# A change to a kernel

A Trainium2 kernel in Tile for eight cores. Each change is traced through the code before it is run; then its result is given, and at the end why.

## The inputs

From the reference program:

~~~python
kernel_name = 'mk_cond_resid_d2_seqx_r4_6558fc'
~~~

The reference program's inputs, by name, type and shape, before any split over the cores:

~~~text
x: bfloat16 [2, 1024, 256]
cond_256: bfloat16 [2, 64]
L0_cond_q_right: bfloat16 [4, 64]
L0_cond_spectral_gate: bfloat16 [1, 1, 1, 64]
L1_cond_Wq: bfloat16 [256, 256]
L1_cond_Wk: bfloat16 [256, 256]
L1_cond_Wv: bfloat16 [256, 256]
L1_cond_Wo: bfloat16 [256, 256]
L1_cond_g1w: bfloat16 [256, 64]
L1_cond_g1b: bfloat16 [256]
L1_cond_b1w: bfloat16 [256, 64]
L1_cond_b1b: bfloat16 [256]
L1_cond_g2w: bfloat16 [256, 64]
L1_cond_g2b: bfloat16 [256]
L1_cond_b2w: bfloat16 [256, 64]
L1_cond_b2b: bfloat16 [256]
L1_cond_gate_w: bfloat16 [1024, 256]
L1_cond_hid_w: bfloat16 [1024, 256]
L1_cond_out_w: bfloat16 [256, 1024]
~~~

## The kernel

This version passes the check below.

~~~python
import ml_dtypes
import numpy as np
from contextlib import ExitStack
import concourse.bass as bass
from concourse import mybir
from concourse.libnrt import PhysicalAddress
from concourse.replica_groups import get_dma_mask_from_physical, logical_to_physical_core_id
BF = mybir.dt.bfloat16
F32 = mybir.dt.float32
I32 = mybir.dt.int32
ACT = mybir.ActivationFunctionType
OP = mybir.AluOpType
AX = mybir.AxisListType
ET = mybir.EngineType
D_LO, D_HI = 1e-20, 1e30
def input_shard_spec():
    own = ("core_b", "hbm")
    return {
        "x": ("core_a", own, None),
        "L1_cond_gate_w": (own, None),
        "L1_cond_hid_w": (own, None),
        "L1_cond_out_w": (None, own),
    }
C_ID, C_DG, C_EYE, C_MSK, C_SEL = 0, 128, 192, 200, 208
N_SEL = 32
C_END = C_SEL + 2 * N_SEL
def _const_table():
    ls = np.array([[0, -1, -1, -1], [1, 0, -1, 1], [1, 1, 0, -1], [1, -1, 1, 0]], np.float32)
    rx = np.zeros((4, 4, 4), np.float32)
    rx[0] = np.eye(4)
    rx[1] = [[0, -1, 0, 0], [1, 0, 0, 0], [0, 0, 0, 1], [0, 0, -1, 0]]
    rx[2] = [[0, 0, -1, 0], [0, 0, 0, -1], [1, 0, 0, 0], [0, 1, 0, 0]]
    rx[3] = [[0, 0, 0, -1], [0, 0, 1, 0], [0, -1, 0, 0], [1, 0, 0, 0]]
    rx[1:] *= -1.0
    tab = np.zeros((128, C_END), np.float32)
    tab[:, C_ID:C_ID + 128] = np.eye(128)
    eye = np.eye(4)
    for p in range(128):
        jj = p // 64
        tab[p, C_DG + p % 64] = 1.0
        for i in range(4):
            for jt in range(2):
                tab[p, C_EYE + i * 2 + jt] = eye[i, 2 * jt + jj]
        tab[p, C_MSK + p // 16] = 0.25
    for jj in range(2):
        s = tab[:, C_SEL + jj * N_SEL:]
        s[0, 0:16] = eye.reshape(16)
        s[1, 0:16] = ls.reshape(16)
        for i in range(4):
            for jt in range(2):
                s[2 + i, 16 + jt * 4:20 + jt * 4] = rx[i].T[2 * jt + jj]
        s[0, 24] = s[1, 25] = 1.0
        for i in range(4):
            s[2 + i, 28 + i] = 1.0
    return tab
def kernel(tc, ins, outs):
    nc = tc.nc
    x = ins["x"].rearrange("b t d -> (b t) d")
    out = outs[0].rearrange("b t d -> (b t) d")
    W = lambda n: ins["L1_cond_" + n]
    table = nc.inline_tensor(_const_table().astype(ml_dtypes.bfloat16), name="const_table")
    pe, a, v, g, sp = nc.tensor, nc.scalar, nc.vector, nc.gpsimd, nc.sync
    with ExitStack() as es:
        cp = es.enter_context(tc.tile_pool(name="cp", bufs=1))
        wk = es.enter_context(tc.tile_pool(name="wk", bufs=2))
        pp = es.enter_context(tc.tile_pool(name="pp", bufs=7))
        ps = es.enter_context(tc.tile_pool(name="ps", bufs=1, space=bass.MemoryType.PSUM))
        ct = lambda shape, dt, name: cp.tile(shape, dt, name=name)
        wt_ = lambda shape, dt, name: wk.tile(shape, dt, tag=name, name=name)
        ntile = [0]
        def bank(b, nb=1):
            ntile[0] += 1
            return ps.tile([128, 512 * nb], F32, name=f"ps{ntile[0]}", offset=b * 2048)
        landA = ct([128, 8, 256], BF, "landA")
        landB = ct([128, 8, 258], BF, "landB")
        landR = ct([128, 8, 256], BF, "landR")
        v.memset(landB[:, :, 256:257], 1.0)
        KR = ct([128, 3, 512], BF, "KR")
        VR = ct([128, 3, 544], BF, "VR")
        FR = ct([128, 3, 1536], BF, "FR")
        cc = es.enter_context(tc.collective(replica_groups=[list(range(8))],
                                            shared_outs=[landA[:], landB[:], landR[:], KR[:], VR[:], FR[:]], sems=5))
        kvsem, fsem, semA, semB, semR = cc.sems
        main = tc.manual_schedule(engines={ET.PE, ET.Activation, ET.DVE, ET.Pool, ET.SP})
        main.__enter__()
        qn = ct([6, 64], BF, "qn")
        gt = ct([1, 64], BF, "gt")
        tab = ct([128, C_END], BF, "tab")
        xs = ct([128, 2, 256], BF, "xs")
        gw = ct([128, 4, 2, 64], BF, "gw")
        gb = ct([128, 4, 2], BF, "gb")
        tb = ct([128, 64], BF, "tb")
        wn = {n: ct([128, 2, 256], BF, n) for n in ["Wq", "Wk", "Wv", "Wo", "gate_w", "hid_w", "out_w"]}
        qp = lambda n: W(n).rearrange("(q p) d -> p q d", p=128)
        qb = lambda n: W(n).rearrange("(q p) -> p q", p=128)
        sp.dma_start(out=tab[:], in_=table[:, :])
        a.dma_start(out=qn[0:2], in_=ins["cond_256"][:, :])
        sp.dma_start(out=qn[2:6], in_=ins["L0_cond_q_right"][:, :])
        a.dma_start(out=gt[:], in_=ins["L0_cond_spectral_gate"].rearrange("a b c d -> (a b c) d"))
        a.dma_start(out=wn["Wv"][:], in_=qp("Wv"))
        a.preload_act_table_set("natural_log_exp_and_others")
        sp.dma_start(out=xs[:], in_=x.rearrange("(q p) d -> p q d", p=128))
        for i, n in enumerate(["g1", "b1"]):
            g.dma_start(out=gw[:, i], in_=qp(n + "w"))
        sp.dma_start(out=wn["Wq"][:], in_=qp("Wq"))
        sp.dma_start(out=wn["Wk"][:], in_=qp("Wk"))
        bat = sp.snap(sp.partition_id() // 4)
        sp.dma_start(out=tb[:], in_=ins["cond_256"][bass.ds(bat, 1), :].partition_broadcast(128))
        for i, n in enumerate(["g1", "b1"]):
            sp.dma_start(out=gb[:, i], in_=qb(n + "b"))
        for n in ["gate_w", "hid_w", "out_w", "Wo"]:
            sp.dma_start(out=wn[n][:], in_=qp(n))
        for i, n in ((2, "g2"), (3, "b2")):
            sp.dma_start(out=gw[:, i], in_=qp(n + "w"))
            sp.dma_start(out=gb[:, i], in_=qb(n + "b"))
        ident = tab[:, C_ID:C_ID + 128]
        jk = ct([128, 512], BF, "jk")
        VA = ct([128, 544], BF, "VA")
        VAv = VA[:].rearrange("p (k h d) -> p k h d", k=2, h=16)
        v.memset(jk[:], 0.0)
        jones = ct([128, 128], BF, "jones")
        v.memset(jones[:], 1.0)
        mean = ct([128, 128], BF, "mean")
        v.memset(mean[:], 1.0 / 256)
        mhalf = ct([128, 1], F32, "mhalf")
        v.memset(mhalf[:], -0.5)
        v.memset(VAv[:, :, :, 16:17], 1.0)
        epsn = ct([128, 1], F32, "epsn")
        epsq = ct([128, 1], F32, "epsq")
        v.memset(epsn[:], 1e-6)
        v.memset(epsq[:], 1e-8)
        def warm(k, tile, n=512):
            for _ in range(k):
                pe.matmul(tile[:, 0:n], jk[:, 0:128], jk[:, 0:n], start=True, stop=True)
        oJ = bank(7)
        warm(4, oJ)
        mf = ct([128, 8], F32, "mf")
        g.tensor_copy(mf[:], tab[:, C_MSK:C_MSK + 8])
        tq = bank(0)
        for jj in range(2):
            r = slice(64 * jj, 64 * jj + 64)
            pe.matmul(tq[r, 0:N_SEL], qn[:], tab[0:6, C_SEL + jj * N_SEL:C_SEL + (jj + 1) * N_SEL],
                      start=True, stop=True)
        tg = bank(1)
        for jj in range(2):
            r = slice(64 * jj, 64 * jj + 64)
            pe.matmul(tg[r, 0:1], gt[:], jones[0:1, 0:1], start=True, stop=True)
        qs = ct([128, N_SEL], F32, "qs")
        v.tensor_copy(qs[:], tq[:, 0:N_SEL])
        sq = ct([128, 2, 4], F32, "sq")
        q8 = qs[:, 24:32].rearrange("p (a b) -> p a b", a=2)
        v.tensor_mul(sq[:], q8, q8)
        nn = ct([128, 2], F32, "nn")
        lnn = ct([128, 2], F32, "lnn")
        lns = ct([128, 1], F32, "lns")
        rs = ct([128, 1], F32, "rs")
        prod = ct([128, 4, 2, 4], F32, "prod")
        Lb = qs[:, 0:16].rearrange("p (i o k) -> p i o k", i=4, o=1).broadcast_to([128, 4, 2, 4])
        Rb = qs[:, 16:24].rearrange("p (o j k) -> p o j k", o=1, j=2).broadcast_to([128, 4, 2, 4])
        M8 = ct([128, 8], F32, "M8")
        v.tensor_reduce(nn[:], sq[:], AX.X, OP.add)
        a.activation(lnn[:], nn[:], ACT.Ln, bias=epsq[:], accum_out=lns[:])
        a.activation(rs[:], lns[:], ACT.Exp, scale=-0.5)
        v.tensor_tensor(prod[:], Lb, Rb, OP.mult)
        v.tensor_reduce(M8[:].rearrange("p (i j) -> p i j", i=4), prod[:], AX.X, OP.add)
        v.tensor_scalar(M8[:], M8[:], tg[:, 0:1], None, OP.mult)
        M = ct([128, 4, 2], BF, "M")
        v.scalar_tensor_tensor(M[:].rearrange("p i j -> p (i j)"), M8[:], rs[:], tab[:, C_EYE:C_EYE + 8],
                               OP.mult, OP.add)
        A = ct([128, 2, 256], BF, "A")
        A2 = ct([128, 2, 256], BF, "A2")
        dg = tab[:, C_DG:C_DG + 64].rearrange("p (o c) -> p o c", o=1).broadcast_to([128, 4, 64])
        for jt in range(2):
            v.tensor_tensor(A[:, jt].rearrange("p (i c) -> p i c", i=4), dg,
                            M[:, :, jt:jt + 1].broadcast_to([128, 4, 64]), OP.mult)
        gains, gprods, bbs = [], [], []
        def gain_products(s):
            gp = ct([128, 4, 64], F32, f"gprod{s}")
            g.tensor_tensor(gp[:], gw[:, 2 * s:2 * s + 2].rearrange("p a q d -> p (a q) d"),
                            tb[:].rearrange("p (o d) -> p o d", o=1).broadcast_to([128, 4, 64]), OP.mult)
            gprods.append(gp)
        def gain_sums(s):
            gs = ct([128, 4], F32, f"gs{s}")
            v.tensor_reduce(gs[:], gprods[s][:], AX.X, OP.add)
            v.tensor_tensor(gs[:], gs[:], gb[:, 2 * s:2 * s + 2].rearrange("p a q -> p (a q)"), OP.add)
            gains.append(gs)
        gain_products(0)
        def transpose4(src, t16):
            for i in range(2):
                for q in range(2):
                    pe.transpose(t16[:, i * 256 + q * 128:i * 256 + q * 128 + 128],
                                 src[:, q, i * 128:(i + 1) * 128], ident)
        flat = lambda t: t.rearrange("p a b -> p (a b)")
        xT = ct([128, 2, 256], BF, "xT")
        wt = {n: ct([128, 2, 256], BF, n + "T") for n in ["Wq", "Wk", "Wv", "Wo"]}
        FW = ct([128, 3, 512], BF, "FW")
        t = bank(2)[:].bitcast(BF)
        transpose4(xs, t)
        a.copy(flat(xT[:]), t[:, 0:512])
        tqk = bank(3)[:].bitcast(BF)
        transpose4(wn["Wq"], tqk)
        KT = ct([128, 2, 256], BF, "KT")
        Qs = ct([128, 2, 2, 128], BF, "Qs")
        QP = ct([128, 2, 2, 8, 128], BF, "QP")
        xn = ct([128, 2, 256], BF, "xn")
        tsl = [slice(q * 128, (q + 1) * 128) for q in range(2)]
        x1T = [bank(4 + q)[:, 0:256] for q in range(2)]
        tv16 = bank(6)[:].bitcast(BF)
        def mean_square(dst, sqs):
            for i in range(2):
                pe.matmul(dst, mean[:], sqs[:, i * 128:(i + 1) * 128], start=i == 0, stop=i == 1)
        def ln_exp(src, eps, name):
            ln = wt_([128, 128], F32, "ln")
            inv = wt_([128, 128], F32, name)
            a.activation(ln[:], src, ACT.Ln, bias=eps)
            a.activation(inv[:], ln[:], ACT.Exp, scale=-0.5)
            return inv
        for q in range(2):
            for c in range(2):
                for i in range(2):
                    pe.matmul(x1T[q][:, c * 128:(c + 1) * 128], A[:, i, c * 128:(c + 1) * 128], xT[:, i, tsl[q]],
                              start=i == 0, stop=i == 1)
            if q == 0:
                transpose4(wn["Wk"], tqk[:, 512:1024])
        sqs = [wt_([128, 256], BF, "sqs") for q in range(2)]
        for q in range(2):
            a.activation(sqs[q][:], x1T[q], ACT.Square)
        v.tensor_copy(flat(wt["Wq"][:]), tqk[:, 0:512])
        v.tensor_copy(flat(wt["Wk"][:]), tqk[:, 512:1024])
        gain_sums(0)
        bbb = ct([128, 2, 128], BF, "bbb")
        for i in range(2):
            v.tensor_scalar(bbb[:, i], jones[:], gains[0][:, 2 + i:3 + i], None, OP.mult)
        ms = [bank(0)[:, 0:128], bank(1)[:, 0:128]]
        t7 = bank(7)
        mean_square(ms[0], sqs[0])
        mean_square(ms[1], sqs[1])
        inv1 = [ln_exp(ms[q], epsn[:], "inv") for q in range(2)]
        transpose4(wn["Wv"], tv16)
        warm(3, t7, 256)
        a.copy(flat(wt["Wv"][:]), tv16[:, 0:512])
        def own_xn(q):
            for i in range(2):
                v.scalar_tensor_tensor(xn[:, i, tsl[q]], x1T[q][:, i * 128:(i + 1) * 128], gains[0][:, i:i + 1],
                                       inv1[q][:], OP.mult, OP.mult)
        pr = {}
        def bias_proj(nm, c, dst):
            for i in range(2):
                pe.matmul(dst, wt[nm][:, i, c * 128:(c + 1) * 128], bbb[:, i], start=i == 0, stop=False)
        def own_proj(q, nm, c, dst):
            for i in range(2):
                pe.matmul(dst, wt[nm][:, i, c * 128:(c + 1) * 128], xn[:, i, tsl[q]], start=False, stop=i == 1)
        def q_masks(lt, c, hs, eng):
            for h in hs:
                if eng is a:
                    a.activation(QP[:, lt, c, h], Qs[:, lt, c], ACT.Copy, scale=mf[:, h:h + 1])
                else:
                    eng.tensor_scalar(QP[:, lt, c, h], Qs[:, lt, c], tab[:, C_MSK + h:C_MSK + h + 1], None, OP.mult)
        def own_v(q, t):
            for i in range(2):
                pe.matmul(t[:, 0:256], bbb[:, i], wt["Wv"][:, i], start=i == 0, stop=False)
            for i in range(2):
                pe.matmul(t[:, 0:256], xn[:, i, tsl[q]], wt["Wv"][:, i], start=False, stop=i == 1)
        def own_v_out():
            v.tensor_copy(VAv[:, :, :, 0:16], vb[:].rearrange("p (k h d) -> p k h d", k=2, h=16))
        def keys(slot, c, kt):
            if slot == 0:
                return KT[:, c, kt * 128:(kt + 1) * 128]
            return KR[:, slot - 1, c * 256 + kt * 128:c * 256 + kt * 128 + 128]
        def vals(slot, kt, h):
            if slot == 0:
                return VAv[:, kt, h, :]
            return VR[:, slot - 1, kt * 272 + h * 17:kt * 272 + h * 17 + 17]
        def fw(n, s):
            j = ("gate_w", "hid_w", "out_w").index(n)
            return (FW[:, j] if s == 0 else FR[:, s - 1, j * 512:(j + 1) * 512]).rearrange("p (i m) -> p i m", i=2)
        own = [[(0, kt, 0, 0, hf) for kt in range(2) for hf in range(2)] +
               [(0, kt, 0, 1, hf) for hf in range(2) for kt in range(2)],
               [(0, kt, 1, c, hf) for c in range(2) for kt in range(2) for hf in range(2)]]
        rem = [[(s, kt, lt, c, hf) for s in range(1, 4) for kt in range(2) for c in range(2) for hf in range(2)]
               for lt in range(2)]
        EARLY = 6
        units = own[0] + own[1][:EARLY] + rem[0] + own[1][EARLY:] + rem[1]
        sizes = [1, 1, 2, 2, 2] + [3] * 18 + [2]
        tiles, k = [], 0
        for w in sizes:
            tiles.append(units[k:k + w])
            k += w
        n = len(tiles)
        St, Pt, O, ndone = {}, {}, {}, {0: 0, 1: 0}
        tile_of = {u: (i, j) for i, us in enumerate(tiles) for j, u in enumerate(us)}
        def scores(i):
            S = St[i] = bank(3 * (i % 2), len(tiles[i]))
            for j, (s, kt, lt, c, hf) in enumerate(tiles[i]):
                pe.matmul(S[:, j * 512:(j + 1) * 512], keys(s, c, kt),
                          QP[:, lt, c, hf * 4:hf * 4 + 4].rearrange("p h l -> p (h l)"), start=True, stop=True)
        def probs(i):
            w = len(tiles[i]) * 512
            P = Pt[i] = pp.tile([128, 1536], BF, tag="P", name="P")
            a.activation(P[:, 0:w], St.pop(i)[:, 0:w], ACT.Exp)
        def weighted(us):
            for u in us:
                s, kt, lt, c, hf = u
                i, j = tile_of[u]
                if lt not in O:
                    O[lt] = bank(6 + lt)
                for hh in range(4):
                    h = c * 8 + hf * 4 + hh
                    pe.matmul(O[lt][:, h * 17:(h + 1) * 17], Pt[i][:, j * 512 + hh * 128:j * 512 + hh * 128 + 128],
                              vals(s, kt, h), start=ndone[lt] == 0, stop=ndone[lt] == 127)
                    ndone[lt] += 1
        twt = {}
        def weight_tr(nm, t16):
            twt[nm] = t16
            transpose4(wn[nm], t16)
        def weight_out(nm):
            dst = flat(wt["Wo"][:]) if nm == "Wo" else FW[:, ("gate_w", "hid_w", "out_w").index(nm)]
            v.tensor_copy(dst, twt[nm][:, 0:512])
        def arms(engines):
            for arm in tc.SwitchCoreId(engines, n=512):
                r = arm.logical % 8
                yield arm, r, lambda d: logical_to_physical_core_id(
                    (arm.logical - r + d) % 128, arm.node_id_4, trn_type="TRN2")
        def send_to_batch(pairs, sem):
            for arm, r, phys in arms([ET.Pool]):
                for s in range(1, 4):
                    dst = phys(r // 4 * 4 + (r + s) % 4)
                    pa = PhysicalAddress.from_phys(dst, node_id=arm.node_id_4)
                    mask = get_dma_mask_from_physical(arm.pa.phys, dst)
                    for src, land_ in pairs:
                        cc.remote_dma(land_[:, 3 - s], src, remote_sem=sem, pid=pa.pnc, routing_id=pa.rid,
                                      dma_engine_mask=mask)
        OT = ct([128, 2, 256], BF, "OT")
        xn2 = ct([128, 2, 256], BF, "xn2")
        act = ct([128, 8, 256], BF, "act")
        resA, resB = landA[:, 0], landB[:, 0]
        okt = ct([128, 2, 16], BF, "okt")
        k4 = lambda t: t.rearrange("p (k l) -> p k l", k=4)
        class Tail:
            def __init__(self, lt):
                self.lt = lt
                self.ls = slice(lt * 128, (lt + 1) * 128)
                self.hv, self.e = {}, {}
            def norm(self):
                Ov = self.Ov = O[self.lt][:, 0:272].rearrange("p (h d) -> p h d", h=16)
                rec = wt_([128, 16, 1], F32, "rec")
                v.reciprocal(rec[:], Ov[:, :, 16:17])
                On = self.On = wt_([128, 256], BF, "On")
                v.tensor_tensor(On[:].rearrange("p (h d) -> p h d", h=16), Ov[:, :, 0:16],
                                rec[:].broadcast_to([128, 16, 16]), OP.mult)
            def check(self):
                ok = wt_([128, 16, 1], F32, "ok")
                v.tensor_scalar(ok[:], self.Ov[:, :, 16:17], D_LO, None, OP.is_ge)
                v.scalar_tensor_tensor(okt[:, self.lt].rearrange("p (h o) -> p h o", o=1),
                                       self.Ov[:, :, 16:17], D_HI, ok[:], OP.is_le, OP.mult)
            def tr(self, b):
                t16 = bank(b)[:].bitcast(BF)
                for i in range(2):
                    pe.transpose(t16[:, i * 128:(i + 1) * 128], self.On[:, i * 128:(i + 1) * 128], ident)
                v.tensor_copy(OT[:, :, self.ls], t16[:, 0:256].rearrange("p (i l) -> p i l", i=2))
            def h0(self, b):
                self.h = bank(b)[:, 0:256]
                for c in range(2):
                    for i in range(2):
                        pe.matmul(self.h[:, c * 128:(c + 1) * 128], A[:, i, c * 128:(c + 1) * 128],
                                  xT[:, i, self.ls], start=c == 0 and i == 0, stop=False)
            def h1(self):
                for c in range(2):
                    for i in range(2):
                        pe.matmul(self.h[:, c * 128:(c + 1) * 128], wt["Wo"][:, i, c * 128:(c + 1) * 128],
                                  OT[:, i, self.ls], start=False, stop=c == 1 and i == 1)
            def square_act(self):
                self.sq = wt_([128, 256], BF, "sqs")
                a.activation(self.sq[:], self.h, ACT.Square)
            def square_dve(self):
                hs = wt_([128, 256], F32, "hs")
                v.tensor_copy(hs[:], self.h)
                self.h = hs[:]
                self.sq = wt_([128, 256], BF, "sqs")
                v.tensor_tensor(self.sq[:], hs[:], hs[:], OP.mult)
            def scale_g(self):
                self.hg = wt_([128, 256], F32, "hg")
                for i in range(2):
                    cs = slice(i * 128, (i + 1) * 128)
                    v.tensor_scalar(self.hg[:, cs], self.h[:, cs], gains[1][:, i:i + 1], None, OP.mult)
            def rms_pool(self, b):
                t = bank(b)
                for i in range(2):
                    pe.matmul(t[:, 0:1], self.sq[:, i * 128:(i + 1) * 128], mean[:, 0:1], start=i == 0, stop=i == 1)
                ss = wt_([128, 1], F32, "ss")
                self.inv1 = wt_([128, 1], F32, "inv1")
                v.tensor_scalar(ss[:], t[:, 0:1], 1e-6, None, OP.add)
                g.tensor_tensor(self.inv1[:], ss[:], mhalf[:], OP.pow)
            def spread(self, b):
                dgi = wt_([128, 128], BF, "dgi")
                v.tensor_scalar(dgi[:], ident, self.inv1[:], None, OP.mult)
                self.inv = bank(b)[:, 0:128]
                pe.matmul(self.inv, jones[:], dgi[:], start=True, stop=True)
            def xn(self):
                us = [wt_([128, 128], F32, f"u{i}") for i in range(2)]
                for i in range(2):
                    v.tensor_tensor(us[i][:], self.hg[:, i * 128:(i + 1) * 128], self.inv, OP.mult)
                a.activation(xn2[:, 0, self.ls], us[0][:], ACT.Identity, bias=gains[1][:, 2:3])
                v.tensor_scalar(xn2[:, 1, self.ls], us[1][:], gains[1][:, 3:4], None, OP.add)
            def xn_dve(self):
                for i in range(2):
                    u = wt_([128, 128], F32, f"u{i}")
                    v.tensor_tensor(u[:], self.hg[:, i * 128:(i + 1) * 128], self.inv, OP.mult)
                    v.tensor_scalar(xn2[:, i, self.ls], u[:], gains[1][:, 2 + i:3 + i], None, OP.add)
            def proj(self, nm, hf, b, ks=range(4)):
                if 0 in ks:
                    self.hv[nm, hf] = bank(b)
                t = self.hv[nm, hf]
                for k in ks:
                    w = fw(nm, hf * 2 + k // 2)
                    for i in range(2):
                        pe.matmul(t[:, k * 128:(k + 1) * 128], w[:, i, (k % 2) * 128:(k % 2) * 128 + 128],
                                  xn2[:, i, self.ls], start=i == 0, stop=i == 1)
            def keep(self, nm, hf):
                k = ct([128, 512], F32, f"{nm}{hf}")
                v.tensor_copy(k[:], self.hv[nm, hf][:])
                self.hv[nm, hf] = k
            def silu(self, hf):
                self.e[hf] = wt_([128, 512], F32, "e")
                a.activation(self.e[hf][:], self.hv["gate_w", hf][:], ACT.Silu)
            def silu_out(self, hf, parts=1):
                w = 4 // parts
                for k in range(0, 4, w):
                    v.tensor_tensor(act[:, hf * 4 + k:hf * 4 + k + w, self.ls], k4(self.e[hf][:])[:, k:k + w],
                                    k4(self.hv["hid_w", hf][:])[:, k:k + w], OP.mult)
            def y0(self, b):
                self.y = bank(b)
                for i in range(2):
                    pe.matmul(self.y[:, 0:256], xT[:, i, self.ls], A2[:, i], start=i == 0, stop=False)
                    pe.matmul(self.y[:, 0:256], OT[:, i, self.ls], wt["Wo"][:, i], start=False, stop=False)
            def y1(self, hf):
                for k in range(hf * 4, hf * 4 + 4):
                    pe.matmul(self.y[:, 0:256], act[:, k, self.ls], fw("out_w", k // 2)[:, k % 2],
                              start=False, stop=k == 7)
            def out(self, eng):
                dst = (resA, resB[:, 0:256])[self.lt]
                if eng is a:
                    a.copy(dst, self.y[:, 0:256])
                else:
                    v.tensor_copy(dst, self.y[:, 0:256])
        TA, TB = Tail(0), Tail(1)
        slots = {i: [] for i in range(n)}
        def at(i, *fs):
            slots[i] += fs
        iA = max(tile_of[u][0] for u in rem[0])
        late = own[1][:EARLY]
        lag = {0: [], 1: tiles[0], 2: tiles[1] + tiles[2]}
        def late_weights():
            t = bank(7)[:].bitcast(BF)
            twt["out_w"], twt["Wo"] = t[:, 0:512], t[:, 512:1024]
        def part(nm, i):
            for q in range(2):
                pe.transpose(twt[nm][:, i * 256 + q * 128:i * 256 + q * 128 + 128],
                             wn[nm][:, q, i * 128:(i + 1) * 128], ident)
        at(5, lambda: weight_out("gate_w"), lambda: weight_out("hid_w"), late_weights, lambda: part("out_w", 0))
        at(6, lambda: part("out_w", 1), lambda: part("Wo", 0))
        at(7, lambda: part("Wo", 1), lambda: weight_out("out_w"), lambda: weight_out("Wo"), lambda: gain_sums(1))
        at(9, lambda: weighted(late[:2]))
        at(10, lambda: weighted(late[2:4]))
        at(11, lambda: weighted(late[4:]))
        at(iA, TA.norm, TA.check)
        pre = {iA + 1: lambda: TA.tr(6)}
        at(iA + 1, lambda: TA.h0(6), TA.h1, TA.square_dve)
        at(iA + 2, lambda: TA.rms_pool(6), TA.scale_g)
        at(iA + 3, lambda: TA.spread(6))
        at(iA + 3, TA.xn_dve)
        at(iA + 4, lambda: TA.proj("gate_w", 0, 6, (0, 1)))
        at(iA + 5, lambda: TA.proj("gate_w", 0, 6, (2, 3)), lambda: TA.keep("gate_w", 0))
        at(iA + 6, lambda: TA.proj("hid_w", 0, 6, (0, 1)))
        at(iA + 7, lambda: TA.proj("hid_w", 0, 6, (2, 3)), lambda: TA.keep("hid_w", 0))
        at(n - 2, lambda: TB.h0(0), lambda: TA.proj("gate_w", 1, 1))
        qc0, kc0, kr, qr, vb = bank(0)[:, 0:128], bank(2)[:, 0:128], bank(3), bank(6), bank(1)
        bias_proj("Wk", 0, kc0)
        bias_proj("Wq", 0, qc0)
        own_xn(0)
        own_proj(0, "Wk", 0, kc0)
        own_proj(0, "Wq", 0, qc0)
        own_xn(1)
        a.copy(KT[:, 0, tsl[0]], kc0)
        v.tensor_copy(Qs[:, 0, 0], qc0)
        bias_proj("Wk", 0, kr[:, 0:128])
        own_proj(1, "Wk", 0, kr[:, 0:128])
        bias_proj("Wq", 1, qr[:, 0:128])
        own_proj(0, "Wq", 1, qr[:, 0:128])
        q_masks(0, 0, range(3), v)
        q_masks(0, 0, (3, 4, 5), a)
        scores(0)
        q_masks(0, 0, (6, 7), v)
        v.tensor_copy(KT[:, 0, tsl[1]], kr[:, 0:128])
        v.tensor_copy(Qs[:, 0, 1], qr[:, 0:128])
        kr = bank(5)
        for q in range(2):
            bias_proj("Wk", 1, kr[:, tsl[q]])
            own_proj(q, "Wk", 1, kr[:, tsl[q]])
        scores(1)
        q_masks(0, 1, range(4), v)
        q_masks(0, 1, (5, 6, 7), g)
        v.tensor_copy(KT[:, 1], kr[:, 0:256])
        t7 = t7[:].bitcast(BF)
        for i in range(n):
            probs(i)
            if i + 2 < n:
                scores(i + 2)
            if i == 0:
                own_v(0, vb)
                own_v(1, vb[:, 256:512])
                own_v_out()
                q_masks(0, 1, (4,), v)
                qr = bank(6)
                for c in range(2):
                    bias_proj("Wq", c, qr[:, c * 128:(c + 1) * 128])
                    own_proj(1, "Wq", c, qr[:, c * 128:(c + 1) * 128])
                v.tensor_copy(Qs[:, 1], qr[:, 0:256].rearrange("p (c l) -> p c l", c=2))
                q_masks(1, 0, range(8), v)
                q_masks(1, 1, range(8), v)
            if i == 2:
                weight_tr("gate_w", t7[:, 0:512])
            if i == 3:
                weight_tr("hid_w", t7[:, 512:1024])
            if i in pre:
                pre[i]()
            weighted(lag.get(i, tiles[i] if i not in (5, 6) else []))
            for f in slots[i]:
                f()
            if i == 1:
                send_to_batch(((KT[:].rearrange("p c m -> p (c m)"), KR), (VA[:], VR)), kvsem)
                cc.wait_inc(kvsem, 6 * 16, acquire=[KR[:], VR[:]])
                gain_products(1)
                g.tensor_scalar(A2[:], A[:], 2.0, None, OP.mult)
            if i == 8:
                send_to_batch(((FW[:].rearrange("p j m -> p (j m)"), FR),), fsem)
                cc.wait_inc(fsem, 3 * 16, acquire=[FR[:]])
        a.preload_act_table_set("silu_and_others")
        TA.proj("hid_w", 1, 2)
        TB.norm()
        TB.tr(3)
        TB.check()
        TA.silu(0)
        TA.y0(5)
        TB.h1()
        TB.square_act()
        TA.silu_out(0)
        TB.rms_pool(4)
        TB.y0(7)
        TA.y1(0)
        TB.scale_g()
        TA.silu(1)
        TB.spread(4)
        TB.xn()
        tcnt = bank(6)
        pe.matmul(tcnt[:, 0:32], jones[:], okt[:].rearrange("p a h -> p (a h)"), start=True, stop=True)
        cnt = ct([128, 1], F32, "cnt")
        cnti = ct([1, 1], I32, "cnti")
        TB.proj("gate_w", 0, 3)
        TB.proj("hid_w", 0, 0)
        TB.silu(0)
        TA.silu_out(1)
        TB.proj("gate_w", 1, 1)
        TB.silu(1)
        TA.y1(1)
        TB.proj("hid_w", 1, 2)
        TB.silu_out(0)
        TA.out(v)
        TB.y1(0)
        TB.silu_out(1, 2)
        TB.y1(1)
        TB.out(a)
        v.tensor_reduce(cnt[:], tcnt[:, 0:32], AX.X, OP.add)
        v.tensor_copy(cnti[:], cnt[0:1])
        v.tensor_scalar(resB[:, 256:258], cnt[:].broadcast_to([128, 2]), 4095.5, None, OP.is_ge)
        def send_to_root(land_, src, sem, arm, r, phys):
            root = phys(0)
            pa = PhysicalAddress.from_phys(root, node_id=arm.node_id_4)
            cc.remote_dma(land_[:, r], src, remote_sem=sem, pid=pa.pnc, routing_id=pa.rid,
                          dma_engine_mask=get_dma_mask_from_physical(arm.pa.phys, root))
        def root_wait(land_, sem, phys):
            nrecv = sum(get_dma_mask_from_physical(phys(s), phys(0)).bit_count() for s in range(1, 8))
            cc.wait_inc(sem, nrecv, acquire=[land_[:, 1:8]])
        halves = out.rearrange("(r q p) d -> q p r d", p=128, q=2)
        def store(q, land_):
            sp.dma_start(out=halves[q], in_=land_[:, :, 0:256])
        for arm, r, phys in arms([ET.Pool, ET.SP]):
            if r == 0:
                cc.wait_entry_barrier(synchronizes=[landA[:]])
                root_wait(landA, semA, phys)
                store(0, landA)
            else:
                send_to_root(landA, resA, semA, arm, r, phys)
        main.__exit__(None, None, None)
        good = nc.values_load(cnti[0:1, 0:1], min_val=0, max_val=4096)
        with tc.If(good < 4096):
            for lt in range(2):
                O[lt] = bank(6 + lt)
                for h in range(16):
                    c, hh = h // 8, h % 8
                    S = bank(3 * (h % 2), 2)
                    for s in range(4):
                        mv = KT[:, c, :] if s == 0 else KR[:, s - 1, c * 256:c * 256 + 256]
                        pe.matmul(S[:, s * 256:(s + 1) * 256], QP[:, lt, c, hh], mv, start=True, stop=True)
                    mx = wt_([128, 1], F32, "mx")
                    v.tensor_reduce(mx[:], S[:], AX.X, OP.max)
                    v.tensor_scalar(mx[:], mx[:], -1.0, None, OP.mult)
                    P = pp.tile([128, 1536], BF, tag="P", name="P")
                    a.activation(P[:, 0:1024], S[:], ACT.Exp, bias=mx[:])
                    t16 = bank(2 + 3 * (h % 2))[:].bitcast(BF)
                    for k in range(8):
                        pe.transpose(t16[:, k * 128:(k + 1) * 128], P[:, k * 128:(k + 1) * 128], ident)
                    PT = pp.tile([128, 1536], BF, tag="P", name="PT")
                    v.tensor_copy(PT[:, 0:1024], t16)
                    for k in range(8):
                        pe.matmul(O[lt][:, h * 17:(h + 1) * 17], PT[:, k * 128:(k + 1) * 128], vals(k // 2, k % 2, h),
                                  start=(h == 0 and k == 0), stop=(h == 15 and k == 7))
                T = Tail(lt)
                T.norm()
                T.tr(3)
                T.h0(4)
                T.h1()
                T.square_act()
                T.rms_pool(5)
                T.scale_g()
                T.spread(5)
                T.xn()
                for hf in range(2):
                    T.proj("gate_w", hf, 0)
                    T.proj("hid_w", hf, 1)
                    T.silu(hf)
                    T.silu_out(hf)
                T.y0(2)
                T.y1(0)
                T.y1(1)
                T.out(a)
        for arm, r, phys in arms([ET.Pool, ET.SP]):
            if r == 0:
                cc.wait_entry_barrier(synchronizes=[landB[:]])
                root_wait(landB, semB, phys)
                store(1, landB)
                root_wait(landR, semR, phys)
            else:
                send_to_root(landB, resB, semB, arm, r, phys)
                send_to_root(landR, resA, semR, arm, r, phys)
        allok = ct([1, 1], F32, "allok")
        alloki = ct([1, 1], I32, "alloki")
        v.tensor_reduce(allok[:], landB[0:1, :, 256], AX.X, OP.min)
        v.tensor_copy(alloki[:], allok[:])
        fine = nc.values_load(alloki[0:1, 0:1], engines=[ET.SP], min_val=0, max_val=1)
        with tc.If(fine < 1):
            for arm, r, phys in arms([ET.SP]):
                if r == 0:
                    sp.dma_start(out=halves[0][:, 0], in_=resA)
                    sp.dma_start(out=halves[0][:, 1:8], in_=landR[:, 1:8])
~~~

## The check

Each version is built for the chip and then run in the instruction-level simulator with its race detector on. The run must end, and the outputs must be finite and agree with the reference within bounds. A version can fail by a data race, a semaphore race, a deadlock, NaN or inf, wrong values, a read of memory that it has not written, or a refusal by the build. The simulator fills memory that was never written with NaN and refuses most reads of bytes that still belong to an earlier tile. Tile gives a tile its slot at its first write; tiles of one tag take their slots in the order in which the code first writes them, while other ready work may be reordered; a deadlock over slots is found when the kernel is built.

## Change 1, to the kernel above

~~~diff
--- before.py
+++ after.py
@@ -102,12 +102,12 @@
         sp.dma_start(out=xs[:], in_=x.rearrange("(q p) d -> p q d", p=128))
         for i, n in enumerate(["g1", "b1"]):
             g.dma_start(out=gw[:, i], in_=qp(n + "w"))
+        for i, n in enumerate(["g1", "b1"]):
+            g.dma_start(out=gb[:, i], in_=qb(n + "b"))
+        bat = sp.snap(sp.partition_id() // 4)
+        sp.dma_start(out=tb[:], in_=ins["cond_256"][bass.ds(bat, 1), :].partition_broadcast(128))
         sp.dma_start(out=wn["Wq"][:], in_=qp("Wq"))
         sp.dma_start(out=wn["Wk"][:], in_=qp("Wk"))
-        bat = sp.snap(sp.partition_id() // 4)
-        sp.dma_start(out=tb[:], in_=ins["cond_256"][bass.ds(bat, 1), :].partition_broadcast(128))
-        for i, n in enumerate(["g1", "b1"]):
-            sp.dma_start(out=gb[:, i], in_=qb(n + "b"))
         for n in ["gate_w", "hid_w", "out_w", "Wo"]:
             sp.dma_start(out=wn[n][:], in_=qp(n))
         for i, n in ((2, "g2"), (3, "b2")):
@@ -133,7 +133,7 @@
             for _ in range(k):
                 pe.matmul(tile[:, 0:n], jk[:, 0:128], jk[:, 0:n], start=True, stop=True)
         oJ = bank(7)
-        warm(4, oJ)
+        warm(5, oJ)
         mf = ct([128, 8], F32, "mf")
         g.tensor_copy(mf[:], tab[:, C_MSK:C_MSK + 8])
         tq = bank(0)
@@ -194,11 +194,11 @@
         xT = ct([128, 2, 256], BF, "xT")
         wt = {n: ct([128, 2, 256], BF, n + "T") for n in ["Wq", "Wk", "Wv", "Wo"]}
         FW = ct([128, 3, 512], BF, "FW")
+        warm(2, oJ)
         t = bank(2)[:].bitcast(BF)
         transpose4(xs, t)
         a.copy(flat(xT[:]), t[:, 0:512])
         tqk = bank(3)[:].bitcast(BF)
-        transpose4(wn["Wq"], tqk)
         KT = ct([128, 2, 256], BF, "KT")
         Qs = ct([128, 2, 2, 128], BF, "Qs")
         QP = ct([128, 2, 2, 8, 128], BF, "QP")
@@ -220,21 +220,21 @@
                 for i in range(2):
                     pe.matmul(x1T[q][:, c * 128:(c + 1) * 128], A[:, i, c * 128:(c + 1) * 128], xT[:, i, tsl[q]],
                               start=i == 0, stop=i == 1)
-            if q == 0:
-                transpose4(wn["Wk"], tqk[:, 512:1024])
         sqs = [wt_([128, 256], BF, "sqs") for q in range(2)]
         for q in range(2):
             a.activation(sqs[q][:], x1T[q], ACT.Square)
+        transpose4(wn["Wq"], tqk)
+        ms = [bank(0)[:, 0:128], bank(1)[:, 0:128]]
+        mean_square(ms[0], sqs[0])
+        transpose4(wn["Wk"], tqk[:, 512:1024])
+        mean_square(ms[1], sqs[1])
+        gain_sums(0)
         v.tensor_copy(flat(wt["Wq"][:]), tqk[:, 0:512])
-        v.tensor_copy(flat(wt["Wk"][:]), tqk[:, 512:1024])
-        gain_sums(0)
         bbb = ct([128, 2, 128], BF, "bbb")
         for i in range(2):
             v.tensor_scalar(bbb[:, i], jones[:], gains[0][:, 2 + i:3 + i], None, OP.mult)
-        ms = [bank(0)[:, 0:128], bank(1)[:, 0:128]]
+        v.tensor_copy(flat(wt["Wk"][:]), tqk[:, 512:1024])
         t7 = bank(7)
-        mean_square(ms[0], sqs[0])
-        mean_square(ms[1], sqs[1])
         inv1 = [ln_exp(ms[q], epsn[:], "inv") for q in range(2)]
         transpose4(wn["Wv"], tv16)
         warm(3, t7, 256)
@@ -261,7 +261,7 @@
                 pe.matmul(t[:, 0:256], bbb[:, i], wt["Wv"][:, i], start=i == 0, stop=False)
             for i in range(2):
                 pe.matmul(t[:, 0:256], xn[:, i, tsl[q]], wt["Wv"][:, i], start=False, stop=i == 1)
-        def own_v_out():
+        def own_v_out(vb):
             v.tensor_copy(VAv[:, :, :, 0:16], vb[:].rearrange("p (k h d) -> p k h d", k=2, h=16))
         def keys(slot, c, kt):
             if slot == 0:
@@ -372,17 +372,15 @@
             def square_act(self):
                 self.sq = wt_([128, 256], BF, "sqs")
                 a.activation(self.sq[:], self.h, ACT.Square)
+                hs = wt_([128, 256], F32, "hs")
+                a.copy(hs[:], self.h)
+                self.h = hs[:]
             def square_dve(self):
                 hs = wt_([128, 256], F32, "hs")
                 v.tensor_copy(hs[:], self.h)
                 self.h = hs[:]
                 self.sq = wt_([128, 256], BF, "sqs")
                 v.tensor_tensor(self.sq[:], hs[:], hs[:], OP.mult)
-            def scale_g(self):
-                self.hg = wt_([128, 256], F32, "hg")
-                for i in range(2):
-                    cs = slice(i * 128, (i + 1) * 128)
-                    v.tensor_scalar(self.hg[:, cs], self.h[:, cs], gains[1][:, i:i + 1], None, OP.mult)
             def rms_pool(self, b):
                 t = bank(b)
                 for i in range(2):
@@ -399,14 +397,10 @@
             def xn(self):
                 us = [wt_([128, 128], F32, f"u{i}") for i in range(2)]
                 for i in range(2):
-                    v.tensor_tensor(us[i][:], self.hg[:, i * 128:(i + 1) * 128], self.inv, OP.mult)
-                a.activation(xn2[:, 0, self.ls], us[0][:], ACT.Identity, bias=gains[1][:, 2:3])
-                v.tensor_scalar(xn2[:, 1, self.ls], us[1][:], gains[1][:, 3:4], None, OP.add)
-            def xn_dve(self):
+                    v.scalar_tensor_tensor(us[i][:], self.h[:, i * 128:(i + 1) * 128], gains[1][:, i:i + 1], self.inv,
+                                           OP.mult, OP.mult)
                 for i in range(2):
-                    u = wt_([128, 128], F32, f"u{i}")
-                    v.tensor_tensor(u[:], self.hg[:, i * 128:(i + 1) * 128], self.inv, OP.mult)
-                    v.tensor_scalar(xn2[:, i, self.ls], u[:], gains[1][:, 2 + i:3 + i], None, OP.add)
+                    v.tensor_scalar(xn2[:, i, self.ls], us[i][:], gains[1][:, 2 + i:3 + i], None, OP.add)
             def proj(self, nm, hf, b, ks=range(4)):
                 if 0 in ks:
                     self.hv[nm, hf] = bank(b)
@@ -464,17 +458,16 @@
         at(10, lambda: weighted(late[2:4]))
         at(11, lambda: weighted(late[4:]))
         at(iA, TA.norm, TA.check)
-        pre = {iA + 1: lambda: TA.tr(6)}
-        at(iA + 1, lambda: TA.h0(6), TA.h1, TA.square_dve)
-        at(iA + 2, lambda: TA.rms_pool(6), TA.scale_g)
-        at(iA + 3, lambda: TA.spread(6))
-        at(iA + 3, TA.xn_dve)
-        at(iA + 4, lambda: TA.proj("gate_w", 0, 6, (0, 1)))
+        pre = {iA + 4: lambda: TA.spread(6)}
+        at(iA + 1, lambda: TA.tr(6))
+        at(iA + 2, lambda: TA.h0(6), TA.h1, TA.square_dve)
+        at(iA + 3, lambda: TA.rms_pool(6))
+        at(iA + 4, TA.xn, lambda: TA.proj("gate_w", 0, 6, (0, 1)))
         at(iA + 5, lambda: TA.proj("gate_w", 0, 6, (2, 3)), lambda: TA.keep("gate_w", 0))
         at(iA + 6, lambda: TA.proj("hid_w", 0, 6, (0, 1)))
         at(iA + 7, lambda: TA.proj("hid_w", 0, 6, (2, 3)), lambda: TA.keep("hid_w", 0))
-        at(n - 2, lambda: TB.h0(0), lambda: TA.proj("gate_w", 1, 1))
-        qc0, kc0, kr, qr, vb = bank(0)[:, 0:128], bank(2)[:, 0:128], bank(3), bank(6), bank(1)
+        at(n - 2, lambda: TA.proj("gate_w", 1, 1))
+        qc0, kc0, kr, qr = bank(0)[:, 0:128], bank(2)[:, 0:128], bank(3), bank(6)
         bias_proj("Wk", 0, kc0)
         bias_proj("Wq", 0, qc0)
         own_xn(0)
@@ -504,14 +497,17 @@
         t7 = t7[:].bitcast(BF)
         for i in range(n):
             probs(i)
+            if i in pre:
+                pre[i]()
             if i + 2 < n:
                 scores(i + 2)
             if i == 0:
+                vb = bank(2)
                 own_v(0, vb)
                 own_v(1, vb[:, 256:512])
-                own_v_out()
+                own_v_out(vb)
                 q_masks(0, 1, (4,), v)
-                qr = bank(6)
+                qr = bank(5)
                 for c in range(2):
                     bias_proj("Wq", c, qr[:, c * 128:(c + 1) * 128])
                     own_proj(1, "Wq", c, qr[:, c * 128:(c + 1) * 128])
@@ -522,8 +518,6 @@
                 weight_tr("gate_w", t7[:, 0:512])
             if i == 3:
                 weight_tr("hid_w", t7[:, 512:1024])
-            if i in pre:
-                pre[i]()
             weighted(lag.get(i, tiles[i] if i not in (5, 6) else []))
             for f in slots[i]:
                 f()
@@ -536,22 +530,28 @@
                 send_to_batch(((FW[:].rearrange("p j m -> p (j m)"), FR),), fsem)
                 cc.wait_inc(fsem, 3 * 16, acquire=[FR[:]])
         a.preload_act_table_set("silu_and_others")
+        TB.h0(0)
         TA.proj("hid_w", 1, 2)
         TB.norm()
+        TB.check()
         TB.tr(3)
-        TB.check()
         TA.silu(0)
+        TA.silu(1)
         TA.y0(5)
         TB.h1()
         TB.square_act()
         TA.silu_out(0)
+        TA.silu_out(1)
+        TB.y0(7)
         TB.rms_pool(4)
-        TB.y0(7)
         TA.y1(0)
-        TB.scale_g()
-        TA.silu(1)
+        t6 = bank(6)
+        warm(1, t6)
         TB.spread(4)
         TB.xn()
+        TA.y1(1)
+        warm(1, t6)
+        TA.out(a)
         tcnt = bank(6)
         pe.matmul(tcnt[:, 0:32], jones[:], okt[:].rearrange("p a h -> p (a h)"), start=True, stop=True)
         cnt = ct([128, 1], F32, "cnt")
@@ -559,20 +559,17 @@
         TB.proj("gate_w", 0, 3)
         TB.proj("hid_w", 0, 0)
         TB.silu(0)
-        TA.silu_out(1)
+        v.tensor_reduce(cnt[:], tcnt[:, 0:32], AX.X, OP.add)
+        v.tensor_copy(cnti[:], cnt[0:1])
+        v.tensor_scalar(resB[:, 256:258], cnt[:].broadcast_to([128, 2]), 4095.5, None, OP.is_ge)
         TB.proj("gate_w", 1, 1)
         TB.silu(1)
-        TA.y1(1)
         TB.proj("hid_w", 1, 2)
         TB.silu_out(0)
-        TA.out(v)
         TB.y1(0)
         TB.silu_out(1, 2)
         TB.y1(1)
         TB.out(a)
-        v.tensor_reduce(cnt[:], tcnt[:, 0:32], AX.X, OP.add)
-        v.tensor_copy(cnti[:], cnt[0:1])
-        v.tensor_scalar(resB[:, 256:258], cnt[:].broadcast_to([128, 2]), 4095.5, None, OP.is_ge)
         def send_to_root(land_, src, sem, arm, r, phys):
             root = phys(0)
             pa = PhysicalAddress.from_phys(root, node_id=arm.node_id_4)
@@ -622,7 +619,6 @@
                 T.h1()
                 T.square_act()
                 T.rms_pool(5)
-                T.scale_g()
                 T.spread(5)
                 T.xn()
                 for hf in range(2):
~~~

### Trace

1. Hunks in order.
   - Loads: `gb[:, 0:2]` moves from SP to Pool; `bat` and `tb` move earlier on SP.
   - `warm(5, oJ)`, plus `warm(2, oJ)` before the x transposes (bank 7).
   - Wq and Wk transposes (bank 3) move after the squares; `ms` (banks 0, 1) moves up; `gain_sums(0)` and the Wk copy are reordered.
   - `own_v_out(vb)` takes a parameter.
   - `square_act` also copies h to `hs`; `scale_g` and `xn_dve` go; `xn` uses `scalar_tensor_tensor`.
   - Tail A slots shift: tr at iA+1, h0/h1 at iA+2, rms at iA+3, spread in `pre` at iA+4. `pre` runs before `scores(i + 2)`.
   - `vb` becomes bank 2, the second `qr` bank 5.
   - End: `TB.h0(0)` after the loop, both TA silus early, `t6` warms on bank 6, `TA.out(a)`, count reduction earlier. The fallback drops `scale_g`.

2. Loads. Are `tb`, `gw` and `gb` written before `gain_products(0)` and `gain_sums(0)`? All three are still issued before those reads, and Tile derives the completion waits. The `gb[:, 2:4]` loads stay on SP and hit other columns. A plain copy may be issued from Pool. `bat` is defined before its use in `bass.ds(bat, 1)`.

3. Bank 7 at the start. `oJ` is written by 5 and then 2 matmuls. The next bank 7 tile is `t7 = bank(7)`, first written by `warm(3, t7, 256)`, later in PE order. No other bank 7 tile comes between, and `jk` is memset before.

4. Bank 3. The Wq transposes fill `tqk[:, 0:512]`, then `mean_square(ms[0])` goes to bank 0, then the Wk transposes fill 512:1024, then `ms[1]` goes to bank 1. Can the Vector copy of Wq collide with the Wk transposes? The copy comes later in the code, so Tile serializes the same-bank pair within this one tile. A transpose clears written bits of bank 3 only, and nothing accumulates there.

5. Banks 0 and 1 for `ms`. Earlier tiles are `tq`, read by the `qs` copy, and `tg`, read by the M8 multiply; both reads precede in code. Vector now runs `gain_sums(0)`, Wq copy, `bbb`, Wk copy. `bbb` reads `gains[0]` after its append. PE's `bias_proj` waits for all of these, and none waits for `bias_proj`, so no cycle.

6. Banks 2 and 5 at i = 0. `tiles` sizes are 1,1,2,2,2, then 3 eighteen times, then 2: n = 24. `scores(0)` uses bank 0, `scores(1)` bank 3, `scores(2)` banks 0-1. `vb = bank(2)`: the earlier `kc0` was read by `a.copy(KT[:, 0, tsl[0]], kc0)`, before. The next bank 2 user is `scores(6)` (banks 0-2), at i = 4, after `own_v_out(vb)`. The second group in `vb` starts with `start=True`; it clears bits only, and the first group is finished, so its data stays.
   `qr = bank(5)`: the previous `kr` was read by `v.tensor_copy(KT[:, 1], kr[:, 0:256])`. `scores(3)` takes banks 3-4; `scores(5)` takes 3-5 at i = 3, after the `Qs[:, 1]` copy. O[0] opens on bank 6 at i = 1; the first `qr` there was read into `Qs[:, 0, 1]`.

7. Tail A. Units 0..37 end rem[0]: 8 in five tiles, 30 in ten, so iA = 14. At 14, `weighted` finishes O[0], then norm and check read it. Bank 6 in order:
   - 15: tr, read by the OT copy.
   - 16: h0, then h1 reads OT; `square_dve` copies h to `hs`.
   - 17: `rms_pool`, whose read is `ss`; Pool makes `inv1`.
   - 18: `spread` before `scores(20)`; then after `weighted`, `xn` reads `self.inv`; then gate projection.
   
   Each bank 6 tile has its last reader issued before the next tile's first write. Does the early `spread` on PE wait for something behind it? Its `dgi` needs `inv1` from Pool, which needs `ss` from trip 17. Pool stands behind the FR wait of trip 8, met by sends already issued on each core.

8. Operands of the new `xn`. `self.h` is `hs[:]` in SBUF on both paths: `square_dve` sets it for TA, the new `square_act` for TB and the fallback. `gains[1]` is a [128,1] fp32 scalar from slot 7. `self.inv` is the only PSUM tensor; the Trainium skill's PSUM page allows a Vector instruction one. `hg` has no remaining reader, and no call to `scale_g` or `xn_dve` remains.

9. Trip 22 and the end. `probs(22)` reads banks 0-2, then TA gate hf 1 takes bank 1. After the loop, `TB.h0(0)` takes bank 0 and hid hf 1 bank 2. `scores(23)` held banks 3-4 and was read by `probs(23)`, so `TB.tr(3)`, `y0(5)` and `rms_pool(4)` are free to write. `h0` opens bank 0 and `h1` continues it with no other bank 0 write between, so the accumulation stands.

10. Tag `e`, 2 slots. `TA.silu(0)`, `TA.silu(1)` fill them; `TA.silu_out(0)` and `(1)` read both before `TB.silu(0)` asks for a third. `TA.silu_out(1)` also reads bank 2, before `TB.proj("hid_w", 1, 2)`. Tag `hs`: TA then TB, two slots; the fallback's third follows `TA.xn`. `u0`, `u1` are first written in the order of creation.

11. Bank 6 late. `keep("hid_w", 0)` at trip 21 frees it; `t6` is written by a warm, then again after `TA.y1(1)`, then `tcnt` starts. Could `tcnt` overtake the second warm? It is issued after it on PE, and matmuls on PE complete in program order per the Trainium skill's TensorE page. `t6` has no reader, as with `oJ`.

12. Cross-engine cycle at the end. PE: h0, TA hid, tr, y0, h1, y0(7), rms, y1(0), warm, spread, y1(1), warm, count, TB projections. ACT: silu 0, silu 1, Square, copy, `TA.out`, TB silus. Vector: norm, check, OT copy, silu_out 0 and 1, ss, dgi, xn, count, TB silu_out. ACT's Square needs h1, which needs the OT copy, queued before the silu products. PE's y1(0) needs silu_out(0), which needs silu 0 only. `TA.out(a)` needs y1(1), which needs only earlier Vector work; TB silus come after. No edge points backward.

13. The count. `okt` is complete after both checks; `tcnt` is read once. `resB[:, 256:258]` is now written before `TB.out` fills columns 0:256, which are disjoint, and sends come after both. Bank 7 holds `TB.y0(7)` untouched until `y1`; O[1] was read by norm and check first.

14. Weighing. No fault is found. The riskiest new access is the bank 6 sequence with `spread` hoisted ahead of `scores(20)`, closed by the `ss` read at trip 17 and by `TA.xn` standing before the projection in slot 18. The remaining doubt lies in unprinted builder checks. The forecast is that the version should pass.

Verdict before the run: it passes the check (chance of passing: 88 in 100).

### Result

The version passed the check.

## Why change 1 passed

A near version deadlocked:

~~~text
concourse.bass_interp.DeadlockException: Deadlock detected!
Tile ps57_5522 (needed by I-5523, InstMatmult from kernel.py::428) is waiting for a slot of tag 'offset=14336 bytes=2048 bufs=1 align_bytes=32' of pool 'ps' (bufs=1); all of that tag's slots are held by ps33_5144.
If the tiles on a line above must be live at the same time, raise bufs= for their tag or give some of them another tag.
If tiles on the same bytes must be live at the same time, give one of them other bytes, for example with offset= or a larger ring window.
Core 0, ins I-5524, InstMatmult from kernel.py::429 deadlocked waiting for instruction I-5523, InstMatmult from kernel.py::428 to start in instruction I-5524
[cut]
~~~

From that version to this one:

~~~diff
--- before.py
+++ after.py
@@ -534,4 +534,5 @@
         TA.proj("hid_w", 1, 2)
         TB.norm()
+        TB.check()
         TB.tr(3)
         TA.silu(0)
@@ -547,5 +548,4 @@
         t6 = bank(6)
         warm(1, t6)
-        TB.check()
         TB.spread(4)
         TB.xn()
~~~

The weak point is bank 7. O[1] sits there until `TB.norm` and `TB.check` have read `self.Ov`, and `TB.y0(7)` needs the same bytes. The pool has `bufs=1`, so the first `y0` matmul waits for O[1] to be released, and that waits for its readers.

In this version `TB.check()` follows `TB.norm()` directly. Its Vector work needs nothing that PE issues later, so O[1] is freed and `y0` proceeds.

The near version puts `TB.check()` after `warm(1, t6)`. On Vector it then stands behind the `ss` add of `TB.rms_pool(4)`, which needs matmuls issued on PE after `TB.y0(7)`. PE is held at `y0`, Vector at `ss`, and `check` is never reached.

The message fits. Offset 14336 is 7 × 2048, bank 7. `bank` numbers its tiles through `ntile`: counted in the code, the 57th call is the one in `TB.y0(7)` and the 33rd is O[1], opened at trip 9. I-5524 waits for I-5523 to start; they come from adjacent lines, as the two matmuls of `y0` do, so this is the second behind the first. The slot rule is the message's; the queue order comes from the code under `tc.manual_schedule`.

The original kernel also ran `TB.check()` before `TB.y0(7)`, and ran `TB.rms_pool(4)` before it too. This change swaps those last two, so the place of `check` becomes decisive (the swap with the late `check` undone: not run).

On a chip. No chip run of this version is shown, and a pass in the simulator leaves that open.

The trace in hindsight. The forecast was right. Step 13 decided it, with "O[1] was read by norm and check first", on the order in step 12; step 14 named bank 6 as riskiest instead.

Step 7 is false in "Pool stands behind the FR wait of trip 8": `cc.wait_inc` by default holds no engine; later accesses of `FR` wait.

Step 8 is false in "`gains[1]` is a [128,1] fp32 scalar": the tile is [128, 4], and `xn` takes [128, 1] slices of it.

Step 9 derives `y0(5)` from "`scores(23)` held banks 3-4": bank 5 was last held by `scores(21)`, read by `probs(21)`.

Step 12 is false in "which needs silu 0 only": `silu_out(0)` also reads the kept `hid_w`. It is false again in "needs only earlier Vector work": `y1(1)` also reads `FR`.

The doubt about unprinted builder checks is settled for the build.

To carry over. When a reader of a PSUM tile is moved past the first write of the next tile in that single-slot bank, check whether anything ahead of the reader on its queue needs work queued behind that write.
